# A change to a kernel

A Trainium2 kernel in raw Bass. Each change is traced through the code before it is run; then its result is given, and at the end why.

## The inputs

From the reference program:

~~~python
kernel_name = 'mk_decoder_postln_d1_seqx_r8_4365b9'
~~~

The reference program's inputs, by name, type and shape:

~~~text
x: float32 [8, 128, 128]
ctx_1024: float32 [8, 77, 128]
L0_attn_w_qkv: float32 [128, 3072]
L0_attn_w_conv: float32 [16, 1, 13, 1]
L0_attn_w_fc: float32 [1024, 128]
L0_attn_b_fc: float32 [128]
L0_ffn_gate_w: float32 [128, 8]
L0_ffn_w1: float32 [8, 128, 512]
L0_ffn_b1: float32 [8, 512]
L0_ffn_w2: float32 [8, 512, 128]
L0_ffn_b2: float32 [8, 128]
~~~

## The kernel

This version passes the check below. Parts that the changes do not touch are left out, as marked.

~~~python
from contextlib import ExitStack
import concourse.bass as bass
from concourse import mybir
F32 = mybir.dt.float32
U32 = mybir.dt.uint32
ALU = mybir.AluOpType
ACT = mybir.ActivationFunctionType
AX_X = mybir.AxisListType.X
P = 128
B, N, D = 8, 128, 128
H, DH = 16, 64
M = 32
L = N // M
# ... lines 14 to 16 left out
E, F = 8, 512
FK = F // P
# ... lines 19 to 23 left out
NB = B * N // P + E - 1
EPS = 1e-5
BANK = 512
QKL_BANKS = (6, 7, 0, 1, 4, 5, 6, 7)
WT_BANKS = (4, 5, 0, 1, 6, 7)
GG_VECTOR = (5, 7, 9, 11, 13, 15)
U_VECTOR = (0, 2)
# ... lines 31 to 41 stand in the diff
    for _ in range(60):
        r -= (((r - 7) * r + 15) * r - 13) / ((3 * r - 14) * r + 15)
    return r, r - 7, 13 / r
ROOT, QB, QA = cubic_factors()
def program(nc, x, ctx_in, w_qkv, w_conv, w_fc, b_fc, gate_w, w1, b1, w2, b2, out):
    ctx = ExitStack()
    with ctx:
        def sb(name, shape, dtype=F32):
            return ctx.enter_context(nc.sbuf_tensor(name, shape, dtype))
        def sem(name):
            return ctx.enter_context(nc.semaphore(name))
        banks = ctx.enter_context(nc.psum_tensor("banks", [P, 8, BANK], F32))
        bank = [banks[:, i, :] for i in range(8)]
        ident = sb("ident", [P, P])
        eye_a = sb("eye_a", [P, M])
        ones = sb("ones", [1, P])
        x_sb = sb("x_sb", [P, B, D])
        xT = sb("xT", [P, B * N])
        wqkv = sb("wqkv", [P, 3 * H * DH])
        WT = sb("WT", [P, 3, PAIRS, D])
        wfc = sb("wfc", [P, PAIRS, D])
        NV = sb("NV", [P, H, D])
        qkl = sb("qkl", [P, PAIRS, 2, B * M])
        GG = sb("GG", [P, B, 2, H, M])
        A1 = sb("A1", [P, B, H, M])
        E3 = sb("E3", [P, B, HG, N])
# ... lines 68 to 74 left out
        Tt = sb("Tt", [P, H, N])
        taps = sb("taps", [H, K])
        tapr = sb("tapr", [H, 2 * P - 1])
        ctxe = sb("ctxe", [S, B, DE])
        res = sb("res", [P, 2 * DE])
# ... lines 80 to 86 stand in the diff
        before = sb("before", [P, P])
        ones_pp = sb("ones_pp", [P, P])
        counting = sb("counting", [P, P])
        full_at = sb("full_at", [P, 8])
        below = sb("below", [P, E, E])
        block_no = sb("block_no", [1, NB])
        slot_u = sb("slot_u", [P, B], U32)
        expert_u = sb("expert_u", [1, NB], U32)
        number_u = sb("number_u", [P, NB], U32)
        xl = E3T[:, 1, 0:B * M]
        b1n = YT[0:E * FK, 0, 0:P]
        bfc = YT[:, 1, 0:D]
        gg_flat = GG[:].rearrange("p b w h m -> p (b w h m)")
        b1T3 = b1T[:].rearrange("p (e k) -> p e k", e=E)
        CC = gg_flat[:, 0:4096].rearrange("p (b h m) -> p b h m", b=B, h=H)
        U = gg_flat[:, 4096:8192].rearrange("p (b g d) -> p b g d", b=B, g=HG)
        CT = A1[:].rearrange("p b h m -> p (b h m)").rearrange("p (b g n) -> p b g n", b=B, g=HG)
# ... lines 104 to 107 left out
        w2s = E3[:].rearrange("p b g n -> p (b g n)").rearrange("p (e k d) -> p e k d", e=E, k=FK)
        y = wqkv[:, 0:1024].rearrange("p (b d) -> p b d", b=B)
        x1 = wqkv[:, 1024:2048].rearrange("p (b d) -> p b d", b=B)
        xTn = wqkv[:, 2048:3072]
        ctxn = ctxe[:, :, 0:D]
# ... lines 113 to 119 stand in the diff
        qk_flat = qkl[:].rearrange("p a w c -> p (a w c)")
# ... lines 121 to 129 stand in the diff
        in_ffn, in_b1, taps_out, in_T = sem("in_ffn"), sem("in_b1"), sem("taps_out"), sem("in_T")
        zero_done, ident_ready, const_ready = sem("zero_done"), sem("ident_ready"), sem("const_ready")
        taps_zero, taps_rev, taps_ready, xb_ready = (sem("taps_zero"), sem("taps_rev"), sem("taps_ready"),
                                                     sem("xb_ready"))
# ... lines 134 to 161 left out
        gate_scaled, gate_exp, weight_ready = sem("gate_scaled"), sem("gate_exp"), sem("weight_ready")
        counting_ready, slot_no_ready, chosen_ready, sorted_mm = (sem("counting_ready"), sem("slot_no_ready"),
                                                                  sem("chosen_ready"), sem("sorted_mm"))
        in_gate, pos_ready, number_ready = sem("in_gate"), sem("pos_ready"), sem("number_ready")
        minus_half, pads_zero = sem("minus_half"), sem("pads_zero")
        route_const, sel_ready, rank_mm = (sem("route_const"), sem("sel_ready"),
# ... lines 168 to 179 stand in the diff
        cols = {}
        at = 0
        for name, n in (("mx2", GROUPS), ("rs2", GROUPS), ("cs", GROUPS), ("rows", GROUPS), ("peak", 2), ("pk", 2),
                        ("prod", 1), ("cinv", 1), ("c", 1), ("mx1", B * H), ("rs1", B * H), ("nm3", B * HG),
                        ("s3", B * HG), ("r3", B * HG), ("bn", 6 * NB), ("mv", 2 * NB), ("sd", NB), ("rstd", NB),
                        ("mhalf", 1), ("pos", 1),
# ... lines 186 to 189 left out
                        ("slots", HB * E), ("slot", B), ("bexp", NB)):
# ... lines 191 to 193 left out
        def stat(name, lo=0, n=None):
            a, k = cols[name]
            return st[:, a + lo:a + lo + (k if n is None else n)]
        steps = ITERS * CH
        def expert_numbers(engine, lo, hi):
            _, values = nc.values_load_multi_w_load_instructions(expert_u[0:1, lo:hi], engines=[engine], min_val=0,
                                                                 max_val=E - 1)
            return list(values)
# ... lines 202 to 205 left out
        def slot_rows(t):
            return t.ap().rearrange("(j p) c -> p j c", p=P)
# ... lines 208 to 215 left out
        def _(sp):
            sp.dma_start(x_sb[:], x.rearrange("b n d -> n b d")).then_inc(in_x, 16)
            sp.dma_start(wqkv[:, 0:1024], w_qkv[:, 0:1024]).then_inc(in_wq, 16)
            sp.dma_start(wqkv[:, 1024:2048], w_qkv[:, 1024:2048]).then_inc(in_wk, 16)
            sp.dma_start(wqkv[:, 2048:3072], w_qkv[:, 2048:3072]).then_inc(in_wv, 16)
            sp.dma_start(taps[:], w_conv.rearrange("h a k b -> h (a k b)")).then_inc(in_taps, 16)
            sp.dma_start(wfc[:], w_fc.rearrange("(p c) d -> c p d", c=P)).then_inc(in_wfc, 16)
            sp.dma_start(ctxn[:], ctx_in.rearrange("b s d -> s b d")).then_inc(in_ctx, 16)
            sp.dma_start(bfc, b_fc.rearrange("(a d) -> a d", a=1).broadcast_to([P, D])).then_inc(in_bfc, 16)
            sp.dma_start(b1n, b1.rearrange("e (k p) -> (e k) p", k=FK)).then_inc(in_b1, 16)
            sp.wait_ge(taps_ready, 1)
            sp.dma_start(padded.ap(), tapr[:]).then_inc(taps_out, 16)
# ... lines 228 to 243 stand in the diff
            nc.gpsimd.memset(stat("mhalf"), -0.5).then_inc(minus_half, 1)
            nc.gpsimd.memset(stat("carry", HB * E, E), 0.0).then_inc(pads_zero, 1)
            for n in range(2):
                for pad in (stat(f"gm{n}", 0, HB * E), stat(f"gm{n}", 2 * HB * E, E)):
                    nc.gpsimd.memset(pad, 0.0).then_inc(pads_zero, 1)
            nc.gpsimd.memset(ident[:], 0.0).then_inc(zero_done, 1)
            pool.wait_ge(zero_done, 1)
            nc.gpsimd.affine_select(out=ident[:], in_=ident[:], compare_op=ALU.not_equal, fill=1.0, base=0,
                                    pattern=[[-1, P]], channel_multiplier=1).then_inc(ident_ready, 1)
            nc.gpsimd.memset(tapr[:], 0.0).then_inc(taps_zero, 1)
            nc.gpsimd.memset(ones[:], 1.0).then_inc(const_ready, 1)
            for e in range(E):
                nc.gpsimd.memset(prio[:, e:e + 1], float(E - e)).then_inc(const_ready, 1)
# ... lines 257 to 259 left out
            for k in range(8):
                nc.gpsimd.memset(full_at[:, k:k + 1], float(P * k)).then_inc(route_const, 1)
            for j in range(NB):
                nc.gpsimd.memset(block_no[:, j:j + 1], float(j)).then_inc(route_const, 1)
            pool.wait_ge(route_const, 3 + 8 + NB)
# ... lines 265 to 273 left out
            nc.gpsimd.tensor_scalar(tapr[:, P - 1:P], tapr[:, P - 1:P], 1.0, None, ALU.add).then_inc(taps_ready, 1)
            pool.wait_ge(ident_ready, 1)
            for q in range(4):
                eye = ident[quad(q), quad(q)]
                nc.gpsimd.tensor_scalar(eye_a[quad(q), :], eye, QA, None, ALU.mult).then_inc(const_ready, 1)
            pool.wait_ge(const_ready, 1 + E + 4)
            nc.gpsimd.tensor_copy(res[:, 0:D], ident[:]).then_inc(res_ready, 1)
# ... lines 281 to 284 left out
            nc.gpsimd.tensor_tensor(xb[:], x_sb[:], bfc.unsqueeze(1).broadcast_to([P, B, D]), ALU.add
                                    ).then_inc(xb_ready, 1)
            pool.wait_ge(c_ready, 1)
            for n in range(2):
                nc.gpsimd.tensor_scalar(V[:, 16 * n:16 * n + 16, 1, :], A2[:, 16 * n:16 * n + 16], stat("c"), None,
                                        ALU.mult).then_inc(W0_ready, 1)
            for b in range(B):
                pool.wait_ge(rsum3, b + 1)
                nc.gpsimd.tensor_tensor(E3[:, b], E3[:, b], stat("r3", HG * b, HG).unsqueeze(2)
                                        .broadcast_to([P, HG, N]), ALU.mult).then_inc(attn3_ready, 1)
                pool.wait_ge(rsum1, b + 1)
                nc.gpsimd.tensor_tensor(A1[:, b], A1[:, b], stat("rs1", H * b, H).unsqueeze(2)
                                        .broadcast_to([P, H, M]), ALU.mult).then_inc(A1_ready, 1)
            pool.wait_ge(QM_mm, steps)
            nc.gpsimd.memset(xs, 0.0).then_inc(xs_zero, 1)
            pool.wait_ge(counting_ready, 1)
            for n in range(NS):
                nc.gpsimd.tensor_scalar(slot_no[:, P * n:P * n + P], counting[:], float(P * n), None, ALU.add
# ... lines 303 to 314 stand in the diff
                pool.wait_ge(var_ready, n + 1)
                nc.gpsimd.tensor_tensor(stat("rstd", lo, HB), stat("sd", lo, HB), stat("mhalf").broadcast_to([P, HB]),
                                        ALU.pow).then_inc(std_ready, 1)
            def sort_rows(n, lo, hi):
                pool.wait_ge(x2_ready, hi)
                pool.wait_ge(weight_ready, n + 1)
                pool.wait_ge(slot_ready, n + 1)
                for b in range(lo, hi):
                    nc.gpsimd.indirect_dma_start(out=xs_dram.ap(),
                                                 out_offset=bass.IndirectOffsetOnAxis(slot_u[:, b:b + 1], 0),
                                                 in_=x2e[:, b, :], in_offset=None).then_inc(xs_sent, 16)
            for n in range(3):
# ... lines 327 to 335 stand in the diff
                nc.gpsimd.tensor_tensor(stat("rstd", j, 1), stat("sd", j, 1), stat("mhalf"), ALU.pow
                                        ).then_inc(slot_rstd, 1)
            slot_deviation(0)
# ... lines 339 to 345 stand in the diff
                                             in_=ys[:, j, :], in_offset=None, bounds_check=B * N - 1,
                                             oob_is_err=False).then_inc(rows_sent, 16)
        @block.tensor
        def _(pe):
            mm, tr = nc.tensor.matmul, nc.tensor.transpose
            pe.wait_ge(ident_ready, 1)
            pe.wait_ge(in_x, 16)
            for b in range(B):
                i = tr(bank[b // 4][:, P * (b % 4):P * (b % 4 + 1)], x_sb[:, b, :], ident[:])
                if b % 4 == 3:
                    i.then_inc(xT_mm, 1)
            def weights_transposed(pairs):
                for m in pairs:
                    n = m // 4
                    i = tr(bank[WT_BANKS[n]][:, P * (m % 4):P * (m % 4) + P], wqkv[:, P * m:P * m + P], ident[:])
# ... lines 361 to 367 left out
            def landmarks(p):
# ... lines 369 to 374 left out
                for w in range(2):
                    i = mm(bank[QKL_BANKS[p]][:, 256 * w:256 * w + 256], wqkv[:, 1024 * w + P * p:1024 * w + P * p + P],
                           xl, start=True, stop=True)
                i.then_inc(qkl_mm, 1)
            def sim2(hg):
                pe.wait_ge(qkl_even, hg + 1)
                pe.wait_ge(qkl_odd, hg + 1)
                for b in range(B):
                    for h in range(4 * hg, 4 * hg + 4):
                        k = slice(DH * (h % 2), DH * (h % 2) + DH)
                        c = ((b % 4) * HG + hg) * M
                        i = mm(bank[2 + b // 4][quad(h % 4), c:c + M], qkl[k, h // 2, 0, M * b:M * b + M],
# ... lines 387 to 402 left out
            for h in range(H):
# ... lines 404 to 410 left out
                mm(bank[(4 + h) % 8][:, 0:256], WT[k, 0, h // 2, :], qkl[k, h // 2, 1, :], start=True, stop=True)
                mm(bank[(4 + h) % 8][:, 256:512], WT[k, 1, h // 2, :], qkl[k, h // 2, 0, :],
                   start=True, stop=True).then_inc(GG_mm, 1)
            def peaks():
                pe.wait_ge(peak_ready, 1)
                for w in range(2):
                    i = tr(bank[3][0:1, P * w:P * w + P], stat("peak", w, 1), ident[:])
                i.then_inc(peak_mm, 1)
            def scale():
                pe.wait_ge(const_ready, 1)
                pe.wait_ge(cinv_ready, 1)
                mm(bank[3][:, 256:257], ones[:], stat("cinv")[0:1, :], start=True, stop=True).then_inc(c_mm, 1)
# ... lines 423 to 434 left out
            def small_transposes():
# ... lines 436 to 438 left out
                pe.wait_ge(route_const, 3 + 8 + NB + E)
                pe.wait_ge(in_gate, 16)
                mm(bank[7][:, BANK - P - E:BANK - P], ones_pp[:], gw[:], start=True, stop=True)
                mm(bank[7][:, BANK - P:BANK], ones_pp[:], before[:], start=True, stop=True).then_inc(ctxT_mm, 1)
# ... lines 443 to 458 left out
            for s in range(B + 5):
# ... lines 460 to 496 left out
                if 4 <= s < B + 4:
# ... lines 498 to 501 left out
                    mm(bank[0][:], x_sb[:, b, :], E3T[:, b % 2, :], start=True, stop=True).then_inc(YT_mm, 1)
# ... lines 503 to 575 left out
            for b in range(B):
                if b >= 4:
                    pe.wait_ge(CT_even if b % 2 == 0 else CT_odd, (b - 4) // 2 + 1)
                for g in range(HG):
                    i = tr(bank[4 + b % 4][:, N * g:N * g + N], CC[:, b, 4 * g:4 * g + 4].rearrange("p h m -> p (h m)"),
                           ident[:])
# ... lines 582 to 586 left out
            def values(b):
                if b >= 4:
                    pe.wait_ge(*U_stored(b - 4))
                for g in range(HG):
                    for q in range(4):
                        i = mm(bank[b % 4][quad(q), D * g:D * g + D], V[quad(q), HG * b + g, 1, :],
                               R[quad(q), b, g, :], start=True, stop=True)
                i.then_inc(U_mm, 1)
            def attention_output(b):
                pe.wait_ge(*U_stored(b))
                for g in range(HG):
                    i = mm(bank[4 + b // 4][:, D * (b % 4):D * (b % 4) + D], CT[:, b, g, :], U[:, b, g, :],
# ... lines 599 to 613 left out
            def transposed(src, ready, n, done):
                for b in halves[n]:
                    pe.wait_ge(ready, b + 1)
                    i = tr(bank[n][:, N * (b % 4):N * (b % 4) + N], src[:, b, :], ident[:])
                i.then_inc(done, 1)
            def context_scores(n):
                pe.wait_ge(x1T_ready, n + 1)
                for b in halves[n]:
                    i = mm(bank[2 + n][0:S, N * (b % 4):N * (b % 4) + N], ctxT[:, b, :], xTn[:, N * b:N * b + N],
                           start=True, stop=True)
                i.then_inc(cs_mm, 1)
            def context_gates():
                pe.wait_ge(ctxT_ready, 2)
                pe.wait_ge(gwc_ready, 1)
                for b in range(B):
                    i = mm(bank[0][0:S, E * b:E * b + E], ctxT[:, b, :], gwc, start=True, stop=True)
                i.then_inc(ctxg_mm, 1)
            def residual(n):
                pe.wait_ge(res_ready, 2)
                for b in halves[n]:
                    at, w = DE * (b % 2), DE * (2 - b % 2)
                    mm(bank[XA_BANK[n] + b % HB // 2][:, at:at + w], xTn[:, N * b:N * b + N], res[:, 0:w],
                       start=(b % 2 == 0), stop=False)
            def context_values(n):
                pe.wait_ge(gx_ready, n + 1)
                pe.wait_ge(ctxe_ready, 1)
                for b in halves[n]:
                    i = mm(xa_of(b), gx[:, b, :], ctxe[:, b, :], start=False, stop=(b % 2 == 1))
                i.then_inc(xa_mm, 1)
            width = (1 + HB) * E
            def earlier_half():
                for b in range(HB):
                    mm(bank[1][:, 0:width], ones_pp[:],
                       stat("gm0", (HB + b) * E, E).unsqueeze(1).broadcast_to([P, 1 + HB, E]), start=(b == 0), stop=False)
                pe.wait_ge(carry_ready, 1)
                mm(bank[1][:, 0:width], ones[:], stat("carry")[0:1, :], start=False, stop=False)
            def ranks(n):
                pe.wait_ge(sel_ready, n + 1)
                mm(bank[n][:, 0:width], before[:], stat(f"gm{n}", HB * E, width), start=(n == 0), stop=False)
                for k in range(1, 1 + HB):
# ... lines 654 to 666 stand in the diff
            transposed(x1, x1_ready, 0, x1T_mm)
            attention_output(6)
            attention_output(7)
            context_scores(0)
# ... lines 671 to 675 left out
            residual(1)
            ranks(0)
            context_values(1)
            earlier_half()
# ... lines 680 to 720 stand in the diff
                act.wait_ge(xl_ready, i + 1)
                nc.scalar.copy(xT[:, BANK * i:BANK * (i + 1)], bank[i][:]).then_inc(xT_ready, 1)
            def weights_transposed(n):
                act.wait_ge(WT_mm, n + 1)
                nc.scalar.copy(WT[:, n // 2, 4 * (n % 2):4 * (n % 2) + 4, :],
# ... lines 726 to 728 left out
            for p in range(1, PAIRS, 2):
                act.wait_ge(qkl_mm, p + 1)
                nc.scalar.copy(qkl[:, p], bank[QKL_BANKS[p]][:].rearrange("p (w c) -> p w c", w=2)).then_inc(qkl_odd, 1)
# ... lines 732 to 738 left out
            for h in GG_SCALAR:
                act.wait_ge(GG_mm, h + 1)
                nc.scalar.copy(GG[:, :, :, h, :].rearrange("p b w m -> p w b m"),
                bank[(4 + h) % 8][:].rearrange("p (w b m) -> p w b m", w=2, b=B)).then_inc(GG_scalar, 1)
            def head_values(n, first, second):
                act.wait_ge(NV_mm, n + 1)
                nc.scalar.copy(NV[:, 8 * n:8 * n + 8:2, :], bank[first][:].rearrange("p (a d) -> p a d", a=4)
                               ).then_inc(ac, 1)
                nc.scalar.copy(NV[:, 8 * n + 1:8 * n + 8:2, :], bank[second][:].rearrange("p (a d) -> p a d", a=4)
                               ).then_inc(NV_ready, 1)
            def contexts(n):
                act.wait_ge(ctxT_mm, n + 1)
                nc.scalar.copy(ctxT[:, 4 * n:4 * n + 4, :],
                               bank[7 * n][:, 0:4 * S].rearrange("p (a s) -> p a s", a=4)).then_inc(ctxT_ready, 1)
            def small_transposes():
                contexts(1)
                nc.scalar.copy(counting[:], bank[7][:, BANK - P:BANK]).then_inc(counting_ready, 1)
                nc.scalar.mul(gwc, bank[7][:, BANK - P - E:BANK - P], -1.0 / D).then_inc(gsum_ready, 1)
                nc.scalar.copy(b1T[:], bank[7][:, 4 * S:4 * S + E * FK]).then_inc(b1T_ready, 1)
# ... lines 758 to 765 left out
            for s in range(B + 5):
                if 4 <= s < B + 4:
                    act.wait_ge(YT_mm, s - 3)
                    nc.scalar.copy(YT[:, (s - 4) % 2, :], bank[0][:]).then_inc(YT_ready, 1)
                if s < B:
                    act.wait_ge(sim1_shift, s + 1)
                    nc.scalar.activation(A1[:, s], A1[:, s], ACT.Exp, scale=DH ** -0.5 / L).then_inc(exp1_done, 1)
                    act.wait_ge(max3_ready, s + 1)
                    for g in range(HG):
                        nc.scalar.activation(E3[:, s, g, :], bank[5 + s % 2][:, N * g:N * g + N], ACT.Exp,
# ... lines 776 to 784 left out
                if s >= 5:
                    b = s - 5
                    act.wait_ge(R_mm, b + 1)
                    nc.scalar.copy(R[:, b], bank[3 + b % 2][:].rearrange("p (g d) -> p g d", g=HG)).then_inc(R_ready, 1)
            for k in range(steps):
                c, last = k % CH, k >= steps - CH
                if k >= steps - 2:
                    for p in (1, 3) if k == steps - 2 else (5, 7):
                        act.wait_ge(C_mm, p + 1)
                        nc.scalar.copy(CC[:, :, 2 * p:2 * p + 2].rearrange("p b h m -> p h b m"),
# ... lines 795 to 802 left out
            for b in range(1, B, 2):
                act.wait_ge(CT_mm, b + 1)
                nc.scalar.copy(CT[:, b], bank[4 + b % 4][:].rearrange("p (g n) -> p g n", g=HG)).then_inc(CT_odd, 1)
            def values(b):
                act.wait_ge(U_mm, b + 1)
                nc.scalar.copy(U[:, b], bank[b % 4][:].rearrange("p (g d) -> p g d", g=HG)).then_inc(U_scalar, 1)
            def transposed(n, done, ready):
                act.wait_ge(done, n + 1)
                nc.scalar.copy(xTn[:, BANK * n:BANK * n + BANK], bank[n][:]).then_inc(ready, 1)
# ... lines 812 to 820 left out
            def second_norm(n):
                for b in range(HB * n, HB * n + HB):
                    nc.scalar.activation(x2[:, b, :], xa_of(b)[:, 0:D], ACT.Identity, bias=stat("nmr", b, 1),
                                         scale=stat("rstd", b, 1)).then_inc(x2_ready, 1)
# ... lines 825 to 831 left out
            nc.scalar.copy(ctxe[:, :, D:DE], bank[0][0:S, 0:B * E].rearrange("p (b e) -> p b e", b=B)
# ... lines 833 to 835 left out
            nc.scalar.preload_act_table(ACT.Exp)
            for n in range(2):
                act.wait_ge(nmr_ready, n + 1)
# ... lines 839 to 854 stand in the diff
                    act.wait_ge(down_mm, j - 2)
# ... lines 856 to 864 stand in the diff
            v = nc.vector
            count = [0]
            def step(ins):
                ins.then_inc(ve, 1)
                count[0] += 1
            def settle():
                dve.wait_ge(ve, count[0])
            for i in range(2):
                dve.wait_ge(xT_mm, i + 1)
                v.tensor_reduce(xl[:, P * i:P * i + P], bank[i][:].rearrange("p (c l) -> p c l", l=L), AX_X, ALU.add
# ... lines 875 to 878 left out
            for i in range(2):
# ... lines 880 to 884 left out
                v.tensor_tensor(A2[:, g], ps, stat("mx2", 16 * i, 16).unsqueeze(2).broadcast_to([P, 16, M]),
                                ALU.subtract).then_inc(sim2_shift, 1)
            for i in range(2):
                g = slice(16 * i, 16 * i + 16)
                dve.wait_ge(sim2_exp, i + 1)
                step(v.tensor_reduce(stat("rs2", 16 * i, 16), A2[:, g], AX_X, ALU.add))
# ... lines 891 to 893 left out
                v.tensor_tensor(A2[:, g], A2[:, g], stat("rs2", 16 * i, 16).unsqueeze(2).broadcast_to([P, 16, M]),
                                ALU.mult).then_inc(A2_ready, 1)
# ... lines 896 to 906 left out
            step(v.tensor_reduce(stat("cs"), A2[:], AX_X, ALU.add))
            dve.wait_ge(A2T_ready, 1)
            step(v.tensor_reduce(stat("rows"), A2T[:], AX_X, ALU.add))
# ... lines 910 to 916 left out
            step(v.tensor_tensor(stat("prod")[0:1, :], stat("pk", 0, 1)[0:1, :], stat("pk", 1, 1)[0:1, :], ALU.mult))
            settle()
            v.reciprocal(stat("cinv")[0:1, :], stat("prod")[0:1, :]).then_inc(cinv_ready, 1)
            for s in range(B + 3):
                if s == 1:
                    dve.wait_ge(gsum_ready, 1)
                    dve.wait_ge(in_gate, 16)
                    v.tensor_tensor(gwc, gwc, gw[:], ALU.add).then_inc(gwc_ready, 1)
                if s < B:
# ... lines 926 to 932 left out
                    v.tensor_tensor(A1[:, s], ps, stat("mx1", H * s, H).unsqueeze(2).broadcast_to([P, H, M]),
                                    ALU.subtract).then_inc(sim1_shift, 1)
                    v.tensor_scalar(stat("nm3", HG * s, HG), stat("nm3", HG * s, HG), -DH ** -0.5 / L, None,
                                    ALU.mult).then_inc(max3_ready, 1)
# ... lines 937 to 953 left out
            dve.wait_ge(route_const, 3 + 8 + NB + 1)
            step(v.tensor_reduce(stat("pos"), before[:], AX_X, ALU.add))
            settle()
            v.tensor_scalar(stat("pos"), stat("pos"), -1.0, float(N - 1), ALU.mult, ALU.add).then_inc(pos_ready, 1)
            dve.wait_ge(const_ready, 1 + E + 4)
            for k in range(steps):
# ... lines 960 to 971 left out
                if last:
                    v.scalar_tensor_tensor(out=MM[:, g, 1, :], in0=V[:, g, 1, :], scalar=ROOT, in1=ps[:, :, 1, :],
                                           op0=ALU.mult, op1=ALU.subtract).then_inc(MQ_ready, 1)
                else:
                    v.scalar_tensor_tensor(out=MM[:, g].rearrange("p g w m -> p (g w m)"),
                                           in0=V[:, g].rearrange("p g w m -> p (g w m)"), scalar=ROOT,
                                           in1=bank[c % 2][:], op0=ALU.mult, op1=ALU.subtract).then_inc(MQ_ready, 1)
                settle()
                v.tensor_tensor(Q[:, g, :], GB[:, g], ps[:, :, 0, :], ALU.add).then_inc(MQ_ready, 1)
# ... lines 981 to 990 left out
            def variance(n, rows):
                lo = HB * (n % 2)
# ... lines 993 to 998 left out
                v.tensor_scalar(stat("sd", lo, HB), mean_var(lo)[:, :, 1], EPS, None, ALU.add).then_inc(var_ready, 1)
            def mean_var(lo):
                return stat("mv", 2 * lo, 2 * HB).rearrange("p (b w) -> p b w", w=2)
            def first_norm(n):
                lo = HB * n
# ... lines 1004 to 1009 left out
                for b in range(lo, lo + HB):
                    v.tensor_scalar(x1[:, b, :], y[:, b, :], stat("mv", 2 * b, 1), stat("rstd", b, 1),
                                    ALU.subtract, ALU.mult).then_inc(x1_ready, 1)
# ... lines 1013 to 1037 left out
            def shift_and_scale(n):
                dve.wait_ge(std_ready, 3 + n)
                v.tensor_tensor(grid(half("gs", n, E)), grid(half("gp", n, E)),
                                half("rstd", n).unsqueeze(2).broadcast_to(he), ALU.mult).then_inc(gate_scaled, 1)
                v.scalar_tensor_tensor(out=half("nmr", n), in0=mean_var(HB * n)[:, :, 0], scalar=-1.0,
                                       in1=half("rstd", n), op0=ALU.mult, op1=ALU.mult).then_inc(nmr_ready, 1)
            def token_weights(n):
                dve.wait_ge(gate_exp, n + 1)
                step(v.tensor_reduce(half("grs", n), grid(half("gs", n, E)), AX_X, ALU.add))
                settle()
                v.reciprocal(x2e[:, HB * n:HB * n + HB, D], half("grs", n)).then_inc(weight_ready, 1)
# ... lines 1049 to 1067 left out
            def first_slots():
                dve.wait_ge(rank_mm, 1)
                blocks_needed(0, "nb0")
                step(v.tensor_reduce(stat("start"), tri, AX_X, ALU.add))
                settle()
                step(v.scalar_tensor_tensor(out=grid(stat("slots")), in0=stat("start").unsqueeze(1).broadcast_to(he),
                                            scalar=float(P), in1=grid(bank[0][:, 0:HB * E]),
                                            op0=ALU.mult, op1=ALU.add))
                v.tensor_scalar(grid(stat("carry", 0, HB * E))[0:1], stat("start")[0:1, :].unsqueeze(1).broadcast_to([1, HB, E]),
                                float(P), None, ALU.mult).then_inc(carry_ready, 1)
                slots_of(0)
                step(v.tensor_tensor(stat("cum", 0, E), stat("start"), stat("nb0"), ALU.add))
                settle()
                step(v.tensor_scalar(stat("room"), stat("cum", 0, E), -1.0, stat("cum", E - 1, 1), ALU.mult, ALU.add))
                settle()
                step(v.tensor_tensor(stat("base"), stat("room"), stat("start"), ALU.subtract))
            def second_slots():
# ... lines 1085 to 1087 left out
                step(v.tensor_scalar(over, rank, 1.0 / P, None, ALU.mult))
                settle()
                step(v.tensor_tensor(over, over, stat("cum", 0, E).unsqueeze(1).broadcast_to(he), ALU.is_ge))
                blocks_needed(1, "nb")
                step(v.tensor_reduce(stat("move"), tri, AX_X, ALU.add))
                settle()
                step(v.tensor_tensor(stat("start"), stat("move"), stat("base"), ALU.add))
                settle()
                step(v.tensor_tensor(over, over, stat("start").unsqueeze(1).broadcast_to(he), ALU.mult))
                settle()
                step(v.scalar_tensor_tensor(out=grid(stat("slots")), in0=over, scalar=float(P), in1=rank,
                                            op0=ALU.mult, op1=ALU.add))
                slots_of(1)
            def first_experts():
                held = stat("mx1", 0, EARLY * E)[0:1, :].rearrange("p (j e) -> p j e", j=EARLY)
                settle()
                step(v.tensor_tensor(held, stat("cum", 0, E)[0:1, :].unsqueeze(1).broadcast_to([1, EARLY, E]),
                                     block_no[:, 0:EARLY].unsqueeze(2).broadcast_to([1, EARLY, E]), ALU.is_le))
                settle()
                step(v.tensor_reduce(stat("bexp", 0, EARLY)[0:1, :], held, AX_X, ALU.add))
                settle()
                v.tensor_scalar(expert_u[:, 0:EARLY], stat("bexp", 0, EARLY)[0:1, :], float(E - 1), None, ALU.min
                                ).then_inc(expert_ready, 1)
            def other_experts():
                n = NB - EARLY
                held = stat("mx1", 0, n * 2 * E)[0:1, :].rearrange("p (j e) -> p j e", j=n)
                first, second = stat("cum", 0, E)[0:1, :], stat("cum", E, E)[0:1, :]
                bexp = stat("bexp", EARLY, n)[0:1, :]
                step(v.tensor_tensor(second, stat("move")[0:1, :], stat("nb")[0:1, :], ALU.add))
                settle()
                step(v.tensor_tensor(second, second, stat("room")[0:1, :], ALU.add))
                settle()
                step(v.tensor_tensor(held, stat("cum")[0:1, :].unsqueeze(1).broadcast_to([1, n, 2 * E]),
                                     block_no[:, EARLY:].unsqueeze(2).broadcast_to([1, n, 2 * E]), ALU.is_le))
                settle()
                step(v.tensor_reduce(bexp, held, AX_X, ALU.add))
                settle()
                step(v.scalar_tensor_tensor(out=bexp, in0=held[:, :, E - 1], scalar=-float(E), in1=bexp,
                                            op0=ALU.mult, op1=ALU.add))
                settle()
                v.tensor_scalar(expert_u[:, EARLY:], bexp, float(E - 1), None, ALU.min).then_inc(expert_ready, 1)
            def choose(n):
                for b in range(HB * n, HB * n + HB):
                    v.tensor_scalar(chosen[b], slot_no, stat("slot", b, 1), None, ALU.is_equal).then_inc(chosen_ready, 1)
# ... lines 1132 to 1135 left out
            dve.wait_ge(route_const, 3 + 8 + NB + E)
            dve.wait_ge(slot_no_ready, NS)
            select(0)
            second_variance(0)
            first_slots()
            shift_and_scale(0)
# ... lines 1142 to 1195 stand in the diff
    import numpy as np
    import concourse.bacc as bacc
    from concourse.bass_utils import run_bass_kernel_spmd
# ... lines 1199 to 1204 left out
    args.append(nc.dram_tensor("out_x", (B, N, D), F32, kind="ExternalOutput").ap())
# ... lines 1206 to 1208 left out
~~~

## The check

Each version is built for the chip and then run in the instruction-level simulator with its race detector on. The run must end, and the outputs must be finite and agree with the reference within bounds. A version can fail by a data race, a semaphore race, a deadlock, NaN or inf, wrong values, a read of memory that it has not written, or a refusal by the build. The simulator fills memory that was never written with NaN and refuses most reads of bytes that still belong to an earlier tile.

## Change 1, to the kernel above

~~~diff
--- before.py
+++ after.py
@@ -31,11 +31,14 @@
 U_SCALAR = (1, 3, 4, 5, 6, 7)
 GG_SCALAR = tuple(h for h in range(H) if h not in GG_VECTOR)
 ROW = D + 2
-NS = 3
-LOADS = ((0, 2), (2, 6), (6, NB))
+NS = 4
+LOADS = ((NS, 6), (6, NB))
+NO_ROW = 2048.0
+W1_SLOTS, B2_SLOTS = 4, 8
 HB = B // 2
 DE = D + E
 EARLY = 4
+T_BANKS = (6, 7, 4, 5)
 XA_BANK = (6, 4)
 def cubic_factors():
     r = 4.0
@@ -80,7 +83,6 @@
         ctxT = sb("ctxT", [P, B, S])
         xb = sb("xb", [P, B, D])
         gw = sb("gw", [P, E])
-        w1s = sb("w1s", [P, E, F])
         b1T = sb("b1T", [P, E * FK])
         st = sb("st", [P, 1440])
         prio = sb("prio", [P, E])
@@ -113,7 +115,6 @@
         gwc = res[:, D:DE]
         x2e = MM[:].rearrange("p g w m -> p (g w m)")[:, 0:B * ROW].rearrange("p (b c) -> p b c", b=B)
         x2 = x2e[:, :, 0:D]
-        b2s = A1[:].rearrange("p b h m -> p (b h m)")[:, 0:E * D].rearrange("p (e d) -> p e d", e=E)
         slot_no = E3T[:].rearrange("p s c -> p (s c)")[:, 0:NS * P]
         chosen = [A1[:].rearrange("p b h m -> p (b h m)")[:, BANK * n:BANK * n + NS * P] for n in range(2, 8)]
         chosen += [YT[:, n, 0:NS * P] for n in range(2)]
@@ -121,9 +122,10 @@
         xs = WT[:].rearrange("p w a d -> p (w a d)")[:, 0:NB * ROW].rearrange("p (j c) -> p j c", j=NB)
         xsT = qk_flat[:, 0:NB * P].rearrange("p (j t) -> p j t", j=NB)
         ys = qk_flat[:, NB * P:2 * NB * P].rearrange("p (j d) -> p j d", j=NB)
-        w1b = gg_flat[:, 0:3 * F].rearrange("p (s f) -> p s f", s=3)
+        w1b = gg_flat[:, 0:W1_SLOTS * F].rearrange("p (s f) -> p s f", s=W1_SLOTS)
         hT = gg_flat[:, 2048:2048 + 3 * F].rearrange("p (s c) -> p s c", s=3)
-        yt = gg_flat[:, 4096:4096 + 3 * D].rearrange("p (s d) -> p s d", s=3)
+        yt = gg_flat[:, 4096:4096 + 4 * D].rearrange("p (s d) -> p s d", s=4)
+        b2b = gg_flat[:, 5120:5120 + B2_SLOTS * D].rearrange("p (s d) -> p s d", s=B2_SLOTS)
         Q = WT[:].rearrange("p w a d -> p (w a d)")[:, 0:GROUPS * M].rearrange("p (g m) -> p g m", g=GROUPS)
         in_x, in_wq, in_wk, in_wv = sem("in_x"), sem("in_wq"), sem("in_wk"), sem("in_wv")
         in_wfc, in_ctx, in_taps, in_bfc = sem("in_wfc"), sem("in_ctx"), sem("in_taps"), sem("in_bfc")
@@ -168,12 +170,14 @@
                                                        sem("rank_mm"))
         slot_ready, expert_ready, carry_ready = sem("slot_ready"), sem("expert_ready"), sem("carry_ready")
         xs_zero, xs_cleared, xs_sent = sem("xs_zero"), sem("xs_cleared"), sem("xs_sent")
-        xs_loaded = [sem(f"xs_loaded{n}") for n in range(3)]
+        xs_loaded = [sem(f"xs_loaded{n}") for n in range(len(LOADS))]
         xsT_mm, xsT_ready = sem("xsT_mm"), sem("xsT_ready")
         up_mm, h_ready, down_mm, ys_ready = sem("up_mm"), sem("h_ready"), sem("down_mm"), sem("ys_ready")
         down_read, slot_var, slot_rstd, rows_sent = (sem("down_read"), sem("slot_var"), sem("slot_rstd"),
                                                      sem("rows_sent"))
-        w1b_ready = sem("w1b_ready")
+        w1_in = [sem(f"w1_in{n}") for n in range(W1_SLOTS)]
+        b2_in = [sem(f"b2_in{n}") for n in range(B2_SLOTS)]
+        rows_stored = sem("rows_stored")
         padded = nc.dram_tensor("padded_taps", (H, 2 * P - 1), F32)
         xs_dram = nc.dram_tensor("sorted_tokens", (NB * P, ROW), F32)
         toeplitz = bass.AP(padded, 0, [[1, P], [2 * P - 1, H], [1, N]])
@@ -228,16 +232,39 @@
             sp.wait_ge(taps_out, 16)
             sp.dma_start(Tt[:], toeplitz).then_inc(in_T, 16)
             sp.dma_start(gw[:], gate_w).then_inc(in_gate, 16)
-            sp.dma_start(w1s[:], w1.rearrange("e d f -> d e f")).then_inc(in_ffn, 16)
             sp.wait_ge(U_mm, B)
             sp.dma_start(w2s, w2.rearrange("e (k p) d -> p e k d", k=FK)).then_inc(in_ffn, 16)
+            sp.wait_ge(xs_zero, 1)
+            sp.dma_start(slot_rows(xs_dram), xs).then_inc(xs_cleared, 16)
+            def first_weights(j):
+                if j >= W1_SLOTS:
+                    sp.wait_ge(up_mm, j - W1_SLOTS + 1)
+                sp.dma_start(w1b[:, j % W1_SLOTS, :], w1[experts[j], :, :]).then_inc(w1_in[j % W1_SLOTS], 16)
+            def second_bias(j):
+                if j >= B2_SLOTS:
+                    sp.wait_ge(down_read, j - B2_SLOTS + 1)
+                sp.dma_start(b2b[:, j % B2_SLOTS, :], b2.rearrange("(a e) d -> a e d", a=1).broadcast_to([P, E, D])[:, experts[j], :]
+                             ).then_inc(b2_in[j % B2_SLOTS], 16)
             sp.wait_ge(attn_mm, 2)
-            sp.dma_start(b2s, b2.rearrange("(a e) d -> a e d", a=1).broadcast_to([P, E, D])).then_inc(in_ffn, 16)
-            sp.wait_ge(xs_zero, 1 + NB)
-            sp.dma_start(slot_rows(xs_dram), xs).then_inc(xs_cleared, 16)
+            sp.wait_ge(expert_ready, 1)
+            experts = expert_numbers(mybir.EngineType.SP, 0, EARLY)
+            for j in range(EARLY):
+                first_weights(j)
+            for j in range(EARLY):
+                second_bias(j)
+            sp.wait_ge(expert_ready, 2)
+            experts += expert_numbers(mybir.EngineType.SP, EARLY, EARLY + 2)
+            for j in range(EARLY, EARLY + 2):
+                first_weights(j)
             sp.wait_ge(xs_sent, 16 * B)
             for n, (lo, hi) in enumerate(LOADS):
                 sp.dma_start(xs[:, lo:hi, :], slot_rows(xs_dram)[:, lo:hi, :]).then_inc(xs_loaded[n], 16)
+            for j in range(EARLY, EARLY + 2):
+                second_bias(j)
+            for j in range(EARLY + 2, NB):
+                experts += expert_numbers(mybir.EngineType.SP, j, j + 1)
+                first_weights(j)
+                second_bias(j)
             sp.wait_ge(rows_sent, 16 * NB)
         @block.gpsimd
         def _(pool):
@@ -303,12 +330,8 @@
                                         ).then_inc(slot_no_ready, 1)
             pool.wait_ge(pos_ready, 1)
             for b in range(B):
-                nc.gpsimd.tensor_scalar(x2e[:, b, D + 1:ROW], stat("pos"), float(N * b), None, ALU.add
+                nc.gpsimd.tensor_scalar(x2e[:, b, D + 1:ROW], stat("pos"), float(N * b) - NO_ROW, None, ALU.add
                                         ).then_inc(number_ready, 1)
-            pool.wait_ge(xs_zero, 1)
-            for j in range(NB):
-                nc.gpsimd.tensor_scalar(xs[:, j, D + 1:ROW], stat("pos"), float(B * N + P * j), None, ALU.add
-                                        ).then_inc(xs_zero, 1)
             pool.wait_ge(minus_half, 1)
             def deviation(n):
                 lo = HB * (n % 2)
@@ -327,9 +350,9 @@
                 deviation(n)
             pool.wait_ge(xs_cleared, 16)
             pool.wait_ge(number_ready, B)
-            sort_rows(0, 0, HB // 2)
+            sort_rows(0, 0, 1)
             deviation(3)
-            sort_rows(0, HB // 2, HB)
+            sort_rows(0, 1, HB)
             sort_rows(1, HB, B)
             def slot_deviation(j):
                 pool.wait_ge(slot_var, j + 1)
@@ -339,7 +362,7 @@
             for j in range(NB):
                 if j + 1 < NB:
                     slot_deviation(j + 1)
-                pool.wait_ge(number_ready, B + 1 + sum(j >= lo for lo, _ in LOADS[1:]))
+                pool.wait_ge(number_ready, B + 1 + sum(j >= lo for lo, _ in LOADS))
                 pool.wait_ge(ys_ready, j + 1)
                 nc.gpsimd.indirect_dma_start(out=out.rearrange("b n d -> (b n) d"),
                                              out_offset=bass.IndirectOffsetOnAxis(number_u[:, j:j + 1], 0),
@@ -654,13 +677,21 @@
                     i = mm(bank[n][:, 0:width], ones_pp[:], stat(f"gm{n}", (HB - k) * E, width),
                            start=False, stop=(k == HB))
                 i.then_inc(rank_mm, 1)
+            def sorted_cleared():
+                pe.wait_ge(xs_zero, 1)
+                pe.wait_ge(number_ready, B)
+                for n in range(2):
+                    mm(bank[2 + n][:, 0:2 * ROW], ones[:], xs[0:1, 0:2, :], start=True, stop=False)
             def sorted_rows(n):
+                pe.wait_ge(weight_ready, n + 1)
                 for b in halves[n]:
                     pe.wait_ge(x2_ready, b + 1)
                     pe.wait_ge(chosen_ready, b + 1)
-                    i = mm(bank[3][:, 0:NS * P], x2[:, b, :], chosen[b], start=(b == 0), stop=(b == B - 1))
-                if n == 1:
-                    i.then_inc(sorted_mm, 1)
+                    for j in range(NS):
+                        i = mm(bank[2 + j // 2][:, ROW * (j % 2):ROW * (j % 2) + ROW], chosen[b][:, P * j:P * j + P],
+                               x2e[:, b, :], start=False, stop=(b == B - 1 and j % 2 == 1))
+                        if b == B - 1 and j % 2 == 1:
+                            i.then_inc(sorted_mm, 1)
             def keep_busy(n):
                 for _ in range(n):
                     mm(bank[2][:, 0:P], ones_pp[:], ident[:], start=True, stop=True)
@@ -680,41 +711,48 @@
             keep_busy(5)
             ranks(1)
             keep_busy(3)
+            sorted_cleared()
             sorted_rows(0)
-            keep_busy(4)
             sorted_rows(1)
             def tokens_transposed(j):
-                pe.wait_ge(xs_loaded[sum(j >= lo for lo, _ in LOADS[1:])], 16)
-                if j >= NS + 2:
+                if j < NS:
+                    pe.wait_ge(rows_stored, j // 2 + 1)
+                else:
+                    pe.wait_ge(xs_loaded[sum(j >= lo for lo, _ in LOADS[1:])], 16)
                     pe.wait_ge(xsT_ready, j - 1)
-                tr(bank[6 + j % 2][:, 0:P], xs[:, j, 0:D], ident[:]).then_inc(xsT_mm, 1)
+                tr(bank[T_BANKS[j] if j < NS else 6 + j % 2][:, 0:P], xs[:, j, 0:D], ident[:]).then_inc(xsT_mm, 1)
+            def down(j):
+                pe.wait_ge(h_ready, FK * (j + 1))
+                if j >= 2:
+                    pe.wait_ge(down_read, j - 1)
+                for k in range(FK):
+                    i = mm(bank[4 + j % 2][:, 0:D], hT[:, j % 3, P * k:P * k + P], w2s[:, experts[j], k, :],
+                           start=(k == 0), stop=(k == FK - 1))
+                i.then_inc(down_mm, 1)
             pe.wait_ge(expert_ready, 1)
             experts = expert_numbers(mybir.EngineType.PE, 0, EARLY)
+            pe.wait_ge(in_ffn, 16)
+            for j in range(NS):
+                tokens_transposed(j)
             for s in range(NB + 2):
-                if NS <= s + 1 < NB:
-                    tokens_transposed(s + 1)
+                if NS <= s < NB:
+                    tokens_transposed(s)
+                    down(s - 2)
                 if s < NB:
                     pe.wait_ge(xsT_ready, s + 1)
-                    pe.wait_ge(w1b_ready, s + 1)
+                    pe.wait_ge(w1_in[s % W1_SLOTS], 16 * (s // W1_SLOTS + 1))
                     if s >= 3:
                         pe.wait_ge(h_ready, FK * (s - 2))
                     for k in range(FK):
-                        i = mm(bank[s % 3][:, P * k:P * k + P], w1b[:, s % 3, P * k:P * k + P], xsT[:, s, :],
+                        i = mm(bank[s % 3][:, P * k:P * k + P], w1b[:, s % W1_SLOTS, P * k:P * k + P], xsT[:, s, :],
                                start=True, stop=True)
                     i.then_inc(up_mm, 1)
-                if s == 1:
+                if s == NS:
                     pe.wait_ge(expert_ready, 2)
-                if 1 <= s and len(experts) < NB:
+                if NS <= s and len(experts) < NB:
                     experts += expert_numbers(mybir.EngineType.PE, len(experts), len(experts) + 1)
-                if s >= 2:
-                    j = s - 2
-                    pe.wait_ge(h_ready, FK * (j + 1))
-                    if j >= 2:
-                        pe.wait_ge(down_read, j - 1)
-                    for k in range(FK):
-                        i = mm(bank[4 + j % 2][:, 0:D], hT[:, j % 3, P * k:P * k + P], w2s[:, experts[j], k, :],
-                               start=(k == 0), stop=(k == FK - 1))
-                    i.then_inc(down_mm, 1)
+                if 2 <= s < NS or s >= NB:
+                    down(s - 2)
         @block.scalar
         def _(act):
             for i in range(2):
@@ -839,16 +877,20 @@
                 act.wait_ge(std_ready, 3 + n)
                 gate_weights(n)
                 second_norm(n)
+                if n == 0:
+                    act.wait_ge(expert_ready, 1)
+                    experts = expert_numbers(mybir.EngineType.Activation, 0, EARLY)
             nc.scalar.preload_act_table(ACT.Gelu)
-            act.wait_ge(expert_ready, 1)
-            experts = expert_numbers(mybir.EngineType.Activation, 0, EARLY)
             def tokens_transposed(j):
-                act.wait_ge(xsT_mm, j - NS + 1)
-                nc.scalar.copy(xsT[:, j, :], bank[6 + j % 2][:, 0:P]).then_inc(xsT_ready, 1)
+                act.wait_ge(xsT_mm, j + 1)
+                nc.scalar.copy(xsT[:, j, :], bank[T_BANKS[j] if j < NS else 6 + j % 2][:, 0:P]).then_inc(xsT_ready, 1)
+            act.wait_ge(xs_cleared, 16)
             act.wait_ge(sorted_mm, 1)
-            nc.scalar.copy(xsT[:, 0:NS, :], bank[3][:, 0:NS * P].rearrange("p (j t) -> p j t", j=NS)).then_inc(xsT_ready, NS)
+            nc.scalar.copy(xs[:, 0:2, :], bank[2][:, 0:2 * ROW].rearrange("p (j c) -> p j c", j=2)).then_inc(rows_stored, 1)
+            for j in range(NS):
+                tokens_transposed(j)
             for j in range(NB):
-                if NS <= j + 1 < NB:
+                if NS < j + 1 < NB:
                     tokens_transposed(j + 1)
                 act.wait_ge(up_mm, j + 1)
                 if j >= 3:
@@ -856,9 +898,11 @@
                 for k in range(FK):
                     nc.scalar.activation(hT[:, j % 3, P * k:P * k + P], bank[j % 3][:, P * k:P * k + P], ACT.Gelu,
                                          bias=b1T3[:, experts[j], k:k + 1]).then_inc(h_ready, 1)
-                if j == 0:
+                if j + 1 == NS:
+                    tokens_transposed(NS)
+                if j == 1:
                     act.wait_ge(expert_ready, 2)
-                if len(experts) < NB:
+                if 1 <= j and len(experts) < NB:
                     experts += expert_numbers(mybir.EngineType.Activation, len(experts), len(experts) + 1)
         @block.vector
         def _(dve):
@@ -1142,54 +1186,50 @@
             select(1)
             token_weights(0)
             second_variance(1)
+            first_experts()
             choose(0)
+            shift_and_scale(1)
             second_slots()
-            shift_and_scale(1)
+            token_weights(1)
             choose(1)
-            first_experts()
-            token_weights(1)
-            dve.wait_ge(expert_ready, 1)
-            experts = expert_numbers(mybir.EngineType.DVE, 0, EARLY)
-            def first_weights(j):
-                v.tensor_copy(w1b[:, j % 3, :], w1s[:, experts[j], :]).then_inc(w1b_ready, 1)
-            dve.wait_ge(in_ffn, 48)
-            for j in range(3):
-                first_weights(j)
             other_experts()
-            dve.wait_ge(expert_ready, 2)
-            experts += expert_numbers(mybir.EngineType.DVE, EARLY, NB)
-            for s in range(1, NB + 3):
+            def with_bias(j):
+                dve.wait_ge(down_mm, j + 1)
+                dve.wait_ge(b2_in[j % B2_SLOTS], 16 * (j // B2_SLOTS + 1))
+                if j >= 4:
+                    dve.wait_ge(ys_ready, j - 3)
+                v.tensor_tensor(yt[:, j % 4, :], bank[4 + j % 2][:, 0:D], b2b[:, j % B2_SLOTS, :], ALU.add
+                                ).then_inc(down_read, 1)
+            def numbers_taken(lo, hi):
+                v.tensor_scalar(number_u[:, lo:hi], xs[:, lo:hi, D + 1], NO_ROW, None, ALU.add).then_inc(number_ready, 1)
+            def normed(j):
+                dve.wait_ge(slot_rstd, j + 1)
+                v.tensor_scalar(ys[:, j, :], yt[:, j % 4, :], stat("mv", 2 * j, 1), stat("rstd", j, 1),
+                                ALU.subtract, ALU.mult).then_inc(ys_ready, 1)
+            dve.wait_ge(xs_cleared, 16)
+            dve.wait_ge(sorted_mm, 2)
+            v.tensor_copy(xs[:, 2:4, :], bank[3][:, 0:2 * ROW].rearrange("p (j c) -> p j c", j=2)).then_inc(rows_stored, 1)
+            dve.wait_ge(rows_stored, 2)
+            numbers_taken(0, NS)
+            for j in range(NB):
+                with_bias(j)
                 for n, (lo, hi) in enumerate(LOADS):
-                    if s == lo + 1:
+                    if j == lo:
                         dve.wait_ge(xs_loaded[n], 16)
-                        v.tensor_copy(number_u[:, lo:hi], xs[:, lo:hi, D + 1]).then_inc(number_ready, 1)
-                j = s - 2
-                row = yt[:, j % 3, :]
-                if 0 <= j < NB:
-                    dve.wait_ge(down_mm, j + 1)
-                    if j >= 3:
-                        dve.wait_ge(ys_ready, j - 2)
-                    v.tensor_tensor(row, bank[4 + j % 2][:, 0:D], b2s[:, experts[j], :], ALU.add
-                                    ).then_inc(down_read, 1)
-                if s + 2 < NB:
-                    dve.wait_ge(up_mm, s)
-                    first_weights(s + 2)
-                if 0 <= j < NB:
-                    dve.wait_ge(down_read, j + 1)
-                    step(v.scalar_tensor_tensor(out=row, in0=row, scalar=xs[:, j, D:D + 1], in1=xs[:, j, 0:D],
-                                                op0=ALU.mult, op1=ALU.add))
+                        numbers_taken(lo, hi)
+                dve.wait_ge(down_read, j + 1)
+                row = yt[:, j % 4, :]
+                step(v.scalar_tensor_tensor(out=row, in0=row, scalar=xs[:, j, D:D + 1], in1=xs[:, j, 0:D],
+                                            op0=ALU.mult, op1=ALU.add))
                 if j >= 1:
-                    dve.wait_ge(slot_rstd, j)
-                    v.tensor_scalar(ys[:, j - 1, :], yt[:, (j - 1) % 3, :], stat("mv", 2 * j - 2, 1),
-                                    stat("rstd", j - 1, 1), ALU.subtract, ALU.mult).then_inc(ys_ready, 1)
-                if 0 <= j < NB:
-                    settle()
-                    step(v.bn_stats(stat("bn", 6 * j, 6), row))
-                    settle()
-                    step(v.bn_aggr(stat("mv", 2 * j, 2), stat("bn", 6 * j, 6)))
-                    settle()
-                    v.tensor_scalar(stat("sd", j, 1), stat("mv", 2 * j + 1, 1), EPS, None, ALU.add
-                                    ).then_inc(slot_var, 1)
+                    normed(j - 1)
+                settle()
+                step(v.bn_stats(stat("bn", 6 * j, 6), row))
+                settle()
+                step(v.bn_aggr(stat("mv", 2 * j, 2), stat("bn", 6 * j, 6)))
+                settle()
+                v.tensor_scalar(stat("sd", j, 1), stat("mv", 2 * j + 1, 1), EPS, None, ALU.add).then_inc(slot_var, 1)
+            normed(NB - 1)
 INS = ["x", "ctx_1024", "L0_attn_w_qkv", "L0_attn_w_conv", "L0_attn_w_fc", "L0_attn_b_fc", "L0_ffn_gate_w",
        "L0_ffn_w1", "L0_ffn_b1", "L0_ffn_w2", "L0_ffn_b2"]
 def kernel(**inputs):
~~~

### Trace

1. Inventory, in diff order.
- Constants: `NS` 3→4, `LOADS` becomes `((4, 6), (6, 15))`, and `NO_ROW`, `W1_SLOTS`, `B2_SLOTS`, `T_BANKS` are new.
- Buffers: `w1s` and `b2s` go. `w1b` has 4 slots, `yt` has 4 slots, and `b2b` is new in `gg_flat`.
- Semaphores: `w1b_ready` goes; `w1_in[4]`, `b2_in[8]` and `rows_stored` arrive.
- SP: weights and biases are fetched per block by expert number; the clearing DMA moves up.
- Pool: row numbers are shifted by -2048, pad numbers go, and the sort is split 1/3/4.
- PE: `sorted_cleared` is new; `sorted_rows` produces whole token rows in banks 2 and 3; four transposes go to banks 6, 7, 4, 5; `down` is moved.
- ACT: expert loads move, and bank 2 is copied into `xs[:, 0:2]`.
- DVE: routing is reordered, bank 3 is copied into `xs[:, 2:4]`, and the loop is rewritten.

2. Sizes. `NB = 8*128/128 + 7 = 15` and `ROW = 130`. `slot_no` takes 512 columns, which is all of `E3T[:, 0]`. `chosen[b]` takes 512 columns at stride 512, exactly adjacent. `w1b` is columns 0..2047, `hT` 2048..3583, `yt` 4096..4607 and `b2b` 5120..6143, all disjoint. `2*ROW = 260` fp32 columns fit one 512-column bank.

3. Are `CC` and `U` dead when SP writes over them? SP first passes `sp.wait_ge(attn_mm, 2)`, the same wait that earlier protected a write over `CT`. It covers the readers of `U`, and `CC` was consumed to make `CT`. The `w2s` wait moves to PE as `pe.wait_ge(in_ffn, 16)`, matching the single remaining increment shown.

4. Weight rings. Block 0 waits for `w1_in[0]` at 16. Block 4 is fetched after `up_mm >= 1` and waited for at 32; block 14 uses slot 2, is fetched after `up_mm >= 11`, and waits for 64. Only one transfer per slot is in flight, since the previous value was waited for before `up_mm` rose. `b2b` block 8 waits for `down_read >= 1`, and the `with_bias` of block 0 had already passed 16.

5. Could SP block? `first_weights(4)` and `first_weights(5)` need `up_mm` 1 and 2 before the load DMAs are issued. Those matmuls use blocks 0 and 1, whose rows come from PSUM rather than from `xs_loaded`, so the loads are not needed. `second_bias(4)` has no slot wait. On ACT, `expert_ready` 1 follows `token_weights(0)`, whose `gate_exp` ACT supplies before waiting. `deviation(3)` needs `second_variance(1)`, which precedes `first_experts`. None of these lines forms a cycle.

6. Row numbers. A real row carries `pos + 128*b - 2048`; adding 2048 restores it exactly. An empty row holds 0 and becomes 2048, above `bounds_check=B * N - 1`, so it is dropped. `number_ready` reaches 8 from Pool and then 9, 10, 11 from DVE. DVE's first add follows `sorted_mm`, hence follows PE's wait at 8, so that shared counter is ordered. Pool asks 9 for j<4, 10 for j=4 and 5, then 11.

7. The accumulation. `sorted_cleared` writes zeros with `start=True` over columns 0..259 of banks 2 and 3, and every later write uses `start=False`. By the Trainium skill's PSUM page, the bits of those columns are set and the later products add, with no second clear. The even block's last matmul lacks `stop`, but the page says that flag has no observable effect on hardware. At b=7, `sorted_mm` becomes 1 after j=1 (bank 2) and 2 after j=3 (bank 3). PE matmuls complete in program order, so ACT may read bank 2 while PE fills bank 3.

8. Who completes the rows? ACT: `nc.scalar.copy(xs[:, 0:2, :], bank[2]...).then_inc(rows_stored, 1)` after `sorted_mm >= 1`. DVE: `v.tensor_copy(xs[:, 2:4, :], bank[3]...).then_inc(rows_stored, 1)` after `sorted_mm >= 2`. Both also wait for `xs_cleared`, so the clearing DMA has finished reading `xs`.

9. Who waits on it? PE: `pe.wait_ge(rows_stored, j // 2 + 1)`. For j=0 and 1 the value is 1, for j=2 and 3 it is 2. PE then reads `xs[:, 0, 0:D]`, the ACT bytes, on a count of 1.

10. Must the first count be ACT's? DVE's copy waits for `sorted_mm >= 2`, which says only that PE finished; it does not say that ACT's copy finished. DVE has no wait on `rows_stored` or on any ACT event after that copy before its own increment. Its `dve.wait_ge(rows_stored, 2)` comes after it. ACT may still be delayed by `preload_act_table(ACT.Gelu)` or by its copy's duration. So the value 1 can be DVE's, and PE would transpose `xs[:, 0]` before ACT stored it. Even when ACT is first, DVE's increment is unordered with PE's wait for 1. Nothing printed closes this.

11. Does the value 2 suffer likewise? There are two increments in all, so both must have landed; `numbers_taken(0, NS)` and j=2, 3 are sound. The defect is confined to the wait for 1.

12. Later banks. `T_BANKS` 6, 7, 4, 5 held `xa`; `sorted_rows` waited for all eight `x2_ready`, so ACT's reads are over. Transpose 4 reuses bank 6 after `xsT_ready >= 3`; transpose 5 reuses bank 7 after 4. `down(0)` writes bank 4 after `h_ready >= 4`, which ACT reaches only after its four `xsT` copies. At s=4 PE transposes block 4 once `xs_loaded[0]` is 16, and ACT copies it after block 3's Gelu. At s=15 and 16 `down(13)` and `down(14)` finish. `yt` slot j%4 is reused after `ys_ready >= j-3`. These close.

13. Weighing. Space, values and progress hold where the lines are printed. The one open fault is `rows_stored`, raised by two unordered engines and waited for at 1. It can also appear as an unordered access to `xs[:, 0:2]`, but its root is a wait that either engine's increment can meet, so the forecast is a semaphore race at PE's first transposes.

Verdict before the run: it fails with a semaphore race (chance of passing: 8 in 100).

### Result

The version failed with a semaphore race.

~~~text
SemaphoreRace: DVE (I-4441) increments semaphore 240:rows_stored from 1 to 2 and is not ordered after PE (I-2315)'s wait for it >= 1, which can be met by Activation (I-3318) (incremented it to 1) and also by this update: on hardware the wait may pass after either.
~~~

## Trying a fix

Step 10 found it: the Activation copy I-3318 raises `rows_stored` (240) to 1, while DVE's I-4441, raising it to 2, is unordered after PE's wait I-2315. DVE's copy must follow ACT's increment; waiting there needs no further semaphore.

~~~diff
--- before.py
+++ after.py
@@ -1209,4 +1209,5 @@
             dve.wait_ge(xs_cleared, 16)
             dve.wait_ge(sorted_mm, 2)
+            dve.wait_ge(rows_stored, 1)
             v.tensor_copy(xs[:, 2:4, :], bank[3][:, 0:2 * ROW].rearrange("p (j c) -> p j c", j=2)).then_inc(rows_stored, 1)
             dve.wait_ge(rows_stored, 2)
~~~

DVE's increment now follows ACT's, which is the one that PE's wait for 1 counts, so the count 1 always means that `xs[:, 0:2]` is stored. ACT's copy needs `xs_cleared`, `sorted_mm` and routing results that DVE supplies earlier, so no cycle shows. The remaining risk is a fault hidden behind this one, in the rewritten loop or in lines left out; the printed rings and counts close. Chance of passing: 82 in 100.

The patched version passed the check.

The pass confirms the cause in the simulator; the patched version was not run on a chip. The patch cures the fault with more order than needed: the copies into `xs[:, 0:2]` and `xs[:, 2:4]` can no longer overlap. "DVE's copy must follow ACT's increment" is too strong: with one semaphore and PE's wait for 1, only DVE's increment has to follow, and one semaphore per copy would need no such order.

## Why change 1 failed

The rule is that of a wait for at least a count: an increment that it did not count is safe when ordered after the wait, or after the increments that the wait counted. The message reports the case with neither order. Before the change one ACT copy, of rows already transposed in PSUM, served blocks 0 to 2, and in the printed lines no second engine raised its count, `xsT_ready`.

The fault could also show on a chip: the engines run independently, so a DVE copy finishing first would let PE read blocks 0 and 1 of `xs` before ACT stored them (not run).

The trace in hindsight. The trace's forecast was right, and by the true cause. Steps 9 and 10 decided it, including the case where ACT comes first, which is the order that the message reports; step 11 rightly confines the fault to the value 1. Step 3 rested on left-out lines for what `attn_mm` covers, and step 5 on the left-out `gate_weights`. The patched version adds only one wait of DVE for ACT, and its pass shows no further fault in the simulator.

To carry over. When a change lets two engines raise one semaphore by 1 each, check every wait below the full total: unless the later increment is ordered after that wait or after the increments that it counts, either engine can meet it. Order the increments, or give each copy its own semaphore.
